# Iterated attention on leading rows followed by a routed mixture of experts

A Trainium2 kernel in raw Bass, and a series of changes to it. Each change is traced through the code, then its result is given.

The kernel runs iterated attention on the first 16 rows of each of 8 sequences, routes 4096 tokens to 4 of 32 experts each, and adds the expert and shared-expert results back into `x_sb`. Between routing and the expert loops, DVE builds one-hot matrices `hotr` and `hotj` for eight pair columns at a time, ACT and DVE scale `hotr` by pair codes, and PE accumulates their products in `bank[0]` to form the slot tables. Expert bodies then gather tokens through Pool, multiply on PE and scatter results to `pairs_dram`; a late loop handles the remaining shared-expert tiles, and SP stores `out` group by group. The SBUF areas `loopb`, `work`, `small` and `dn_w` are reused by successive phases. All order between engines comes from explicit semaphores, which each engine raises per piece of work and waits on by count.

## The inputs

The reference program's inputs, by name, type and shape:

~~~text
L0_attn_x: float32 [8, 512, 256]
L0_attn_qw: float32 [256, 256]
L0_attn_qb: float32 [256]
L0_attn_kw: float32 [256, 256]
L0_attn_vw: float32 [256, 256]
L0_attn_vb: float32 [256]
L0_attn_ow: float32 [256, 256]
L0_attn_ob: float32 [256]
L0_attn_lna_w: float32 [256]
L0_attn_lnb_w: float32 [256]
L0_attn_lnc_w: float32 [16]
L0_attn_lnd_w: float32 [16]
L0_attn_lqw: float32 [16, 16]
L0_attn_lqb: float32 [16]
L0_attn_lkw: float32 [16, 16]
L0_attn_lkb: float32 [16]
L0_attn_lvw: float32 [16, 16]
L0_attn_lvb: float32 [16]
L0_ffn_router_weight: float32 [32, 256]
L0_ffn_router_bias: float32 [32]
L0_ffn_gate_w: float32 [32, 128, 256]
L0_ffn_up_w: float32 [32, 128, 256]
L0_ffn_down_w: float32 [32, 256, 128]
L0_ffn_shared_gate_w: float32 [256, 256]
L0_ffn_shared_up_w: float32 [256, 256]
L0_ffn_shared_down_w: float32 [256, 256]
~~~

## The kernel

This version passes the check below. Parts that the changes do not touch are left out, as marked.

~~~python
from contextlib import ExitStack
import numpy as np
import concourse.bass as bass
from concourse import mybir
F32 = mybir.dt.float32
BF16 = mybir.dt.bfloat16
I32 = mybir.dt.int32
U16 = mybir.dt.uint16
U32 = mybir.dt.uint32
ALU = mybir.AluOpType
ACT = mybir.ActivationFunctionType
AX = mybir.AxisListType
P = 128
BATCH, CTX, D = 8, 512, 256
HEADS, HD = 16, 16
ROWS = 16
TOKENS = BATCH * CTX
TT = TOKENS // P
REST = (CTX - ROWS) // ROWS
E, I, TOPK = 32, 128, 4
GROUPS, GSIZE, TOPG = 4, 8, 2
PAIRS = TOKENS * TOPK
KC = D // P
EPS = 1e-5
MASKED = -1e30
ITERATIONS = 3
DIFF_LIMIT, DIFF_FACTOR = 0.01, 0.1
ROUTE_SCALE = 2.5
SLOT_TILES = 160
assert (PAIRS + E * (P - 1)) // P <= SLOT_TILES
GROUPS_OF_TILES = [(1, 9), (9, 17), (17, 25), (25, 32)]
POOL_GROUPS = [2, 3]
OUT_GROUPS = [(0, 1), (1, 9), (9, 17), (17, 25), (25, 28), (28, 30), (30, 32)]
LOADS = 8
CODE = 0x800
HOTS = 8
CODED = 5
N_MASKS = 20
N_CONSTS = 27
STEPS = 12
WEIGHT_PARTS = 2 * TOPK + 2
SHARED_AT = [10, 11]
EXPERTS_AT = [s for s in range(STEPS) if s not in SHARED_AT]
NEXP = len(EXPERTS_AT)
BODIES = SLOT_TILES // NEXP
LATE = TT - BODIES
RING = 5
LAG = 3
EIDS = 12
assert LATE % 2 == 0 and NEXP == 2 * RING
ATT_STEPS = 4 + 6 * ITERATIONS - 1 + 3
LOGIT_STEPS = [4 + 6 * it + 2 for it in range(ITERATIONS)]
TILES_AT = [0, 0, 8, 8, 8, 7] + [0] * (ATT_STEPS - 6)
ROUTED_AT = 5
assert sum(TILES_AT) == TT - 1 and TILES_AT[ROUTED_AT]
ROOTS = [1, 1, GROUPS_OF_TILES[0], GROUPS_OF_TILES[1], HEADS, GROUPS_OF_TILES[2], GROUPS_OF_TILES[3],
         *[HEADS] * ITERATIONS, 1]
ROW_PARTS = [("lna", D), ("lnb", D), ("ob", D), ("lqb", HD), ("lkb", HD), ("lvb", HD), ("lnc", HD),
             ("lnd", HD), ("bias", E)]
ROW_AT = {}
for _name, _n in ROW_PARTS:
    ROW_AT[_name] = (sum(n for _, n in ROW_PARTS[:len(ROW_AT)]), _n)
ROW_LEN = sum(n for _, n in ROW_PARTS)
def wait_count(eng, sem, body, per_body, offset, loop_from=1):
    if isinstance(body, int):
        if body * per_body + offset > 0:
            eng.wait_ge(sem, body * per_body + offset)
    else:
        assert loop_from * per_body + offset > 0
        eng.wait_ge(sem, body * per_body + offset)
def late_loop(eng, parts, first):
    def turn_of(turn):
        for i in range(2):
            for part, offset in parts:
                if not isinstance(turn, int) or 0 <= 2 * turn + i + offset < LATE:
                    part(turn, i + offset)
    first()
    turn_of(0)
    turn_of(1)
    with eng.Fori(2, LATE // 2 - 1) as turn:
        turn_of(turn)
    for turn in range(LATE // 2 - 1, LATE // 2 + 2):
        turn_of(turn)
def build_program(nc, x, qkvo, gate_up, down, sh_gate_up, sh_down, router, rows, cols, local, out,
                  tokens_dram, pairs_dram):
    ctx = ExitStack()
    with ctx:
        def sb(name, shape, dt=F32):
            return ctx.enter_context(nc.sbuf_tensor(name, shape, dt))
        def sem(name):
            return ctx.enter_context(nc.semaphore(name))
        bank = [ctx.enter_context(nc.psum_tensor(f"bank{i}", [P, 512], F32)) for i in range(8)]
# ... lines 93 to 110 left out
        pair_at = sb("pair_at", [P, SLOT_TILES], I32)
        tok_at = sb("tok_at", [P, SLOT_TILES + RING], I32)
        eids = sb("eids", [1, BODIES, EIDS], I32)
        def row(name):
            a, n = ROW_AT[name]
            return row_sb[:, a:a + n]
        scratch = sb("scratch", [P, 4 * TOPK * D])
        def piece(k, n=1):
            return scratch[:, k * TT * E:(k + n) * TT * E]
        sc3 = piece(0).rearrange("p (t e) -> p t e", e=E)
        sel = piece(1)
        hot_b = piece(2, 2).bitcast(BF16).rearrange("p (k t e) -> p k t e", k=TOPK, e=E)
        load4 = gu_w[:, 0:2 * LOADS].rearrange("p (s e) c i -> p s (e c i)", s=LOADS
                                               ).rearrange("p s (k d) -> p s k d", k=TOPK)
        work = sb("work", [P, 3, TT * E])
        small = sb("small", [P, 7, TT * GROUPS])
        idxf = sb("idxf", [P, TT, TOPK])
        e_row = sb("e_row", [P, 8, E])
        code_u = sb("code_u", [P, TT * TOPK], U16)
        lower = sb("lower", [P, P], BF16)
        ones_b = sb("ones_b", [P, P], BF16)
        iota_b = sb("iota_b", [P, SLOT_TILES, HOTS], BF16)
        iota_e = sb("iota_e", [P, E])
        iota_g = sb("iota_g", [P, GROUPS])
        iota_p = sb("iota_p", [P, 2])
        ecol = sb("ecol", [P, 4])
        loopb = sb("loopb", [P, 22 * D])
        def lb(k, n=1):
            return loopb[:, k * D:(k + n) * D]
        xg = lb(0, RING).rearrange("p (r d) -> p r d", d=D)
        more = work[:, 1:3, :].rearrange("p a n -> p (a n)")
        yb = [lb(5 + k) for k in range(RING)] + [more[:, k * D:(k + 1) * D] for k in range(NEXP - RING)]
        xs = lb(10, 2).rearrange("p (r d) -> p r d", d=D)
        xT = lb(12, 2).rearrange("p (r c t) -> p r c t", r=2, c=KC)
        silu = lb(14).rearrange("p (r i) -> p r i", r=2)
        hid = lb(15).rearrange("p (r i) -> p r i", r=2)
        hidT = lb(16).rearrange("p (r i) -> p r i", r=2)
        late_x = scratch[:, 0:LATE * D].rearrange("p (t d) -> p t d", t=LATE)
        late_silu = lb(0, 2).rearrange("p (r n) -> p r n", r=2)
        late_up = lb(2, 2).rearrange("p (r n) -> p r n", r=2)
        late_h = lb(17, 2).rearrange("p (r n) -> p r n", r=2)
        late_hidT = lb(19, 2).rearrange("p (r m t) -> p r m t", r=2, m=2)
        late_out = [lb(4), lb(21)]
        hotr = lb(0, 4).bitcast(BF16).rearrange("p (b r h) -> p b r h", b=2, h=HOTS)
        hotj = lb(11, 5).bitcast(BF16).rearrange("p (b j h) -> p b j h", b=2, h=HOTS)
        code_f = lb(16)[:, 0:TT * TOPK]
        top8 = dn_w[:, 18, :].rearrange("p (t j) -> p t j", j=8)
        idx8 = dn_w[:, 19, :].bitcast(U32).rearrange("p (t j) -> p t j", j=8)
        slots = lb(7, 4)
        slot_f = slots[:, 0:TT * TOPK].rearrange("p (t k) -> p t k", k=TOPK)
        slot_i = slots[:, P:4 * P].bitcast(I32).rearrange("p (m n) -> p m n", m=3)
        slot_b = slots[:, 4 * P:5 * P].bitcast(BF16).rearrange("p (m n) -> p m n", m=2)
        table_out = sb("table_out", [P, 1])
        stage_g = sb("stage_g", [P, NEXP], I32)
        stage_s = sb("stage_s", [P, NEXP], I32)
        att_mem = dn_w[:, 0:16, :].rearrange("p e d -> p (e d)")
        att_mem_b = dn_w[:, 16:18, :].rearrange("p e d -> p (e d)")
        w4 = att_mem[:, 0:8 * D].rearrange("p (m c n) -> p m c n", m=4, c=KC)
        head_mask = sb("head_mask", [P, HEADS // 2])
        quad_mask = sb("quad_mask", [P, 4])
        batch_mask = sb("batch_mask", [P, 2, ROWS])
        spread = att_mem_b[:, 0:4 * P].rearrange("p (g a t) -> p g a t", g=4, a=4)
        local_sb = sb("local_sb", [P, 3, HD])
# ... lines 174 to 263 left out
        def _(sp):
            sp.dma_start(x_sb[:, 0, :], x[:, 0:ROWS, :]).then_inc(att_x_in, 16)
            sp.dma_start(row_sb[:, :], rows.to_broadcast([P, ROW_LEN])).then_inc(small_in, 16)
            sp.dma_start(rt_w[:, :, :], router).then_inc(small_in, 16)
            for g, (a, b) in enumerate(GROUPS_OF_TILES):
                sp.dma_start(x_sb[:, a:b, :].rearrange("p j d -> p (j d)"),
                             x_rest[:, :, (a - 1) * D:(b - 1) * D]).then_inc(x_in[g], 16)
            for n, t in enumerate(tile_order):
                if n == TT - 1:
                    for m in range(4):
                        e = slice(8 * m, 8 * m + 8)
                        sp.dma_start(gu_w[:, e], gate_up[:, e]).then_inc(expert_w_in, 16)
                    sp.dma_start(sgu_w[:, :, :, :], sh_gate_up).then_inc(expert_w_in, 16)
                    sp.dma_start(sdn_w[:, :, :], sh_down).then_inc(expert_w_in, 16)
                sp.wait_ge(xn_ready, n + 1)
                sp.dma_start(tok_tiles[:, t, :], xn[:, n % 4, :]).then_inc(tok_stored[n % 4], 16)
            sp.wait_ge(hot_ready, 2)
            for m in range(4):
                e = slice(8 * m, 8 * m + 8)
                sp.dma_start(dn_w[:, e], down[:, e]).then_inc(expert_w_in, 16)
            for s in range(4):
                sp.wait_ge(tok_stored[s], 16 * (TT // 4))
            sp.wait_ge(tables_ready, 1)
            sp.dma_start(xs[:, 0, :], tok_tiles[:, 0, :]).then_inc(shared_in, 16)
            sp.wait_ge(weights_made, 1)
            sp.dma_start(late_x[:, :, :].rearrange("p t d -> p (t d)"),
                         tok_tiles[:, TT - LATE:TT, :].rearrange("p t d -> p (t d)")).then_inc(late_in, 16)
            with sp.Fori(1, BODIES) as body:
                sp.wait_ge(x_turned, body * STEPS)
                sp.dma_start(xs[:, 0, :], tok_tiles[:, bass.ds(body, 1), :].rearrange("p a d -> p (a d)")
                             ).then_inc(shared_in, 16)
            for k in range(NEXP):
                sp.wait_ge(scattered[k], 16 * BODIES)
            def store(a, b):
                if b == 1:
                    sp.dma_start(out[:, 0:ROWS, :], x_sb[:, 0, :]).then_inc(stored, 16)
                else:
                    sp.dma_start(out_rest[:, :, (a - 1) * D:(b - 1) * D],
                                 x_sb[:, a:b, :].rearrange("p j d -> p (j d)")).then_inc(stored, 16)
            for t in range(TT):
                if t >= LOADS:
                    sp.wait_ge(tile_summed, t - LOADS + 1)
                sp.dma_start(load4[:, t % LOADS].rearrange("p k d -> p (k d)"), pair_tiles[:, t, :]
                             ).then_inc(pairs_in[t % LOADS], 16)
                for a, b in OUT_GROUPS:
                    if b == t - LOADS + 1:
                        store(a, b)
            for a, b in OUT_GROUPS:
                if b > TT - LOADS:
                    sp.wait_ge(tile_summed, b)
                    store(a, b)
            sp.wait_ge(stored, 16 * len(OUT_GROUPS))
        @block.gpsimd
        def _(pool):
            made = [0]
            def const(ins):
                made[0] += 1
                ins.then_inc(consts_made, 1)
                pool.wait_ge(consts_made, made[0])
            const(pool.memset(half[:, :], -0.5))
            const(pool.memset(ident[:, :], 0.0))
            const(pool.affine_select(ident[:, :], ident[:, :], [[-1, P]], ALU.not_equal, 1.0, base=0,
                                     channel_multiplier=1))
            rstds = [0]
            def inverse_root(what):
                rstds[0] += 1
                pool.wait_ge(var_ready, rstds[0])
                if what == HEADS:
                    pool.tensor_tensor(hst[:, 3, :], hst[:, 2, :], half[:, 0:HEADS], ALU.pow).then_inc(rstd_ready, 1)
                else:
                    a, b = (0, 1) if what == 1 else what
                    pool.tensor_tensor(rstd[:, a:b], var_e[:, a:b], half[:, a:b], ALU.pow).then_inc(rstd_ready, 1)
# ... lines 336 to 339 left out
                const(pool.affine_select(mask[:, :], mask[:, :], [[-width, n]], ALU.is_ge, 0.0, base=0,
                                         channel_multiplier=1))
                const(pool.affine_select(mask[:, :], mask[:, :], [[width, n]], ALU.is_ge, 0.0, base=width - 1,
                                         channel_multiplier=-1))
            inverse_root(ROOTS[0])
            const(pool.memset(batch_mask[:, :, :], 0.0))
            for g in range(4):
                q = batch_mask[32 * g:32 * g + 32]
                const(pool.affine_select(q[:, 0, :], q[:, 0, :], [[0, ROWS]], ALU.is_ge, MASKED, base=ROWS - 1,
                                         channel_multiplier=-1))
                const(pool.affine_select(q[:, 1, :], q[:, 1, :], [[0, ROWS]], ALU.is_ge, MASKED, base=-ROWS,
                                         channel_multiplier=1))
            assert made[0] == N_MASKS
            inverse_root(ROOTS[1])
            const(pool.iota(iota_b[:, :, :], [[1, SLOT_TILES], [0, HOTS]], base=0, channel_multiplier=0,
                            allow_small_or_imprecise_dtypes=True))
            const(pool.iota(iota_e[:, :], [[1, E]], base=0, channel_multiplier=0,
                            allow_small_or_imprecise_dtypes=True))
            const(pool.iota(iota_g[:, :], [[1, GROUPS]], base=0, channel_multiplier=0,
                            allow_small_or_imprecise_dtypes=True))
            const(pool.iota(iota_p[:, :], [[P, 2]], base=0, channel_multiplier=1,
                            allow_small_or_imprecise_dtypes=True))
            const(pool.iota(code_u[:, :], [[1, TT * TOPK]], base=CODE, channel_multiplier=TT * TOPK,
                            allow_small_or_imprecise_dtypes=True))
            const(pool.affine_select(lower[:, :], ones_b[:, :], [[1, P]], ALU.is_gt, 0.0, base=0,
                                     channel_multiplier=-1))
            const(pool.memset(tok_at[:, SLOT_TILES:], 0))
            assert made[0] == N_CONSTS
            for what in ROOTS[2:]:
                inverse_root(what)
# ... lines 370 to 384 left out
            def gather(k, index):
                pool.indirect_dma_start(out=xg[:, k, :], out_offset=None, in_=tokens_dram,
                                        in_offset=bass.IndirectOffsetOnAxis(ap=index, axis=0)
                                        ).then_inc(gathered[k], 16)
            for k in range(RING):
                gather(k, tok_at[:, k:k + 1])
            def wait_before_dma(sem_, body, per_body, offset):
                wait_count(pool, sem_, body, per_body, offset)
                if not isinstance(body, int):
                    pool.sem_inc(pool_seq, 1)
            def scatter(body, u):
                back, column = divmod(u, NEXP)
                if column % RING == 0:
                    wait_before_dma(pairs_staged, body, 2, 2 * back + column // RING + 1)
                wait_before_dma(y_ready, body, STEPS, back * STEPS + EXPERTS_AT[column] + 1)
                pool.indirect_dma_start(out=pairs_dram,
                                        out_offset=bass.IndirectOffsetOnAxis(ap=stage_s[:, column:column + 1], axis=0),
                                        in_=yb[column], in_offset=None, bounds_check=PAIRS - 1,
                                        oob_is_err=False).then_inc(scattered[column], 16)
            def body_of(body, first, last):
                for u, step in enumerate(EXPERTS_AT):
                    k = u % RING
# ... lines 407 to 419 left out
            def late_input(turn, i):
                wait_count(pool, late_turned, turn, 2, i - 1, 2)
                src = late_x[:, 2 * turn + i, :] if isinstance(turn, int) else (
                    late_x[:, bass.ds(turn * 2 + i, 1), :].rearrange("p a d -> p (a d)"))
                pool.tensor_copy(xs[:, i % 2, :], src).then_inc(late_ready, 1)
            def late_gating(turn, i):
                wait_count(pool, late_gated, turn, 2, i + 1, 2)
                wait_count(pool, late_hturned, turn, 2, i - 1, 2)
                pool.tensor_tensor(late_h[:, i % 2], late_silu[:, i % 2], late_up[:, i % 2], ALU.mult
                                   ).then_inc(late_hid, 1)
            def late_add(turn, i):
                wait_count(pool, late_y, turn, 2, i + 1, 2)
                if isinstance(turn, int):
                    xt = x_sb[:, TT - LATE + 2 * turn + i, :]
                else:
                    xt = x_sb[:, bass.ds(turn * 2 + (TT - LATE + i), 1), :].rearrange("p a d -> p (a d)")
                pool.tensor_tensor(xt, xt, late_out[i % 2], ALU.add).then_inc(late_added, 1)
# ... lines 437 to 441 left out
        def _(act):
# ... lines 443 to 445 left out
            def normalise(n, t):
                if n >= 4:
                    act.wait_ge(tok_stored[n % 4], 16 * (n // 4))
                    act.wait_ge(xn_turned, n - 3)
                act.activation(xn[:, n % 4, :], x_sb[:, t, :], ACT.Identity, bias=shift[:, t:t + 1],
                               scale=rstd[:, t:t + 1]).then_inc(xn_ready, 1)
            def keep_turned(n):
                act.wait_ge(xn_turned, n + 1)
                if n >= 2:
                    act.wait_ge(logits_done, n - 1)
                act.activation(xnT[:, n % 2], turn_ps[n % 2], ACT.Copy).then_inc(xnT_ready, 1)
            def scores(a, b):
                for h in range(2):
                    lo, hi = max(a, 16 * h), min(b, 16 * h + 16)
                    if lo < hi:
                        act.activation(sc3[:, lo:hi, :], logit_ps[h][:, (lo - 16 * h) * E:(hi - 16 * h) * E]
                                       .rearrange("p (t e) -> p t e", e=E), ACT.Sigmoid).then_inc(scores_done, 1)
            def load_table(function):
                act.activation(table_out[:, :], half[:, 0:1], function)
            act.wait_ge(consts_made, 1)
            n = exps = 0
            for step, tiles in enumerate(TILES_AT):
# ... lines 468 to 481 left out
                if step in LOGIT_STEPS:
                    act.wait_ge(att_exp, 2 * exps + 1)
                    act.activation(prob, prob, ACT.Exp, scale=float(HD) ** -0.5).then_inc(att_exp, 1)
                    exps += 1
                if step + 1 in LOGIT_STEPS:
                    act.wait_ge(att_pe, step + 1)
                    act.activation(at_T[:, :, :].rearrange("p c t -> p (c t)"), att_ps[1][:, 0:D], ACT.Copy
                                   ).then_inc(att_ready, 1)
                if step - 1 in LOGIT_STEPS:
                    act.wait_ge(att_pe, step + 1)
                    act.activation(probT[:, :, :].rearrange("p j t -> p (j t)"), att_ps[3][:, :], ACT.Copy
                                   ).then_inc(att_ready, 1)
            load_table(ACT.Sigmoid)
            act.wait_ge(norm_ready, len(GROUPS_OF_TILES) + 1)
            normalise(n, 0)
            keep_turned(n)
            act.wait_ge(logits_done, TT)
            scores(0, 1)
            load_table(ACT.Silu)
            act.activation(code_f[:, :], code_u[:, :].bitcast(BF16), ACT.Copy).then_inc(codes_kept, 1)
            act.wait_ge(codes_kept, 1)
            def code_pairs(i):
                for b in range(2):
                    act.wait_ge(rows_hot, i * 2 + b + 1)
                    for h in range(CODED):
                        if isinstance(i, int):
                            scale = code_f[:, b * HOTS + h:b * HOTS + h + 1]
                        else:
                            scale = code_f[:, bass.ds(i * (2 * HOTS) + (b * HOTS + h), 1)]
                        ins = act.activation(hotr[:, b, :, h], hotr[:, b, :, h], ACT.Copy, scale=scale)
                    ins.then_inc(pairs_coded, 1)
            code_pairs(0)
            with act.Fori(1, TT * TOPK // (2 * HOTS)) as i:
                code_pairs(i)
            def keep_x(body, step):
                wait_count(act, x_turned, body, STEPS, step + 1)
                wait_count(act, gu_done, body, STEPS, step - 1)
                act.activation(xT[:, step % 2], turn_ps[step % 2], ACT.Copy).then_inc(xT_ready, 1)
            def gate(body, step):
                wait_count(act, gu_done, body, STEPS, step + 1)
                wait_count(act, hid_ready, body, STEPS, step - 1)
                act.activation(silu[:, step % 2], bank[2 + step % 2][:, 0:I], ACT.Silu).then_inc(silu_done, 1)
            def stage_tokens(body, h):
                for k in range(RING):
                    wait_count(act, gathered[k], body, 16 * 2, 16 * h if not isinstance(body, int) or body else 0)
                at, first = h * RING, body * NEXP + h * RING
                act.activation(stage_g[:, at:at + RING], tok_at[:, bass.ds(first + RING, RING)], ACT.Copy
                               ).then_inc(tokens_staged, 1)
            def stage_pairs(body, h):
                for k in range(RING):
                    wait_count(act, scattered[h * RING + k], body, 16, 0)
                at, first = h * RING, body * NEXP + h * RING
                act.activation(stage_s[:, at:at + RING], pair_at[:, bass.ds(first, RING)], ACT.Copy
                               ).then_inc(pairs_staged, 1)
            def body_of(body, last):
                for step in range(STEPS):
                    gate(body, step)
# ... lines 539 to 555 left out
            def late_keep_x(turn, i):
                wait_count(act, late_turned, turn, 2, i + 1, 2)
                wait_count(act, late_gu, turn, 2, i - 1, 2)
                act.activation(xT[:, i % 2], turn_ps[i % 2], ACT.Copy).then_inc(late_xT, 1)
            def late_gate(turn, i):
                wait_count(act, late_gu, turn, 2, i + 1, 2)
                wait_count(act, late_hid, turn, 2, i - 1, 2)
                gu = bank[2 + i % 2][:, :].rearrange("p (m k i) -> p m k i", m=2, k=2)
                act.activation(late_silu[:, i % 2].rearrange("p (m i) -> p m i", m=2), gu[:, :, 0, :], ACT.Silu)
                act.activation(late_up[:, i % 2].rearrange("p (m i) -> p m i", m=2), gu[:, :, 1, :], ACT.Copy
                               ).then_inc(late_gated, 1)
            def late_keep_hid(turn, i):
                wait_count(act, late_hturned, turn, 2, i + 1, 2)
                wait_count(act, late_down, turn, 2, i - 1, 2)
                act.activation(late_hidT[:, i % 2].rearrange("p m t -> p (m t)"), bank[4 + i % 2][:, 0:2 * P], ACT.Copy
                               ).then_inc(late_hT, 1)
            def late_keep_y(turn, i):
                wait_count(act, late_down, turn, 2, i + 1, 2)
                wait_count(act, late_added, turn, 2, i - 1, 2)
                act.activation(late_out[i % 2], bank[6 + i % 2][:, 0:D], ACT.Copy).then_inc(late_y, 1)
            act.wait_ge(gu_done, BODIES * STEPS)
            late_loop(act, [(late_gate, 0), (late_keep_x, 1), (late_keep_hid, -1), (late_keep_y, -2)],
                      first=lambda: late_keep_x(0, 0))
        @block.tensor
        def _(pe):
            pe.wait_ge(consts_made, 3)
            pe.wait_ge(small_in, 32)
            def turn(n):
                pe.wait_ge(xn_ready, n + 1)
                if n >= 2:
                    pe.wait_ge(xnT_ready, n - 1)
                for c in range(KC):
                    ins = pe.transpose(turn_ps[n % 2][:, c, :], xn[:, n % 4, c * P:(c + 1) * P], ident[:, :])
                ins.then_inc(xn_turned, 1)
            def logits(n, t):
                pe.wait_ge(xnT_ready, n + 1)
                o = logit_ps[t // 16][:, (t % 16) * E:(t % 16 + 1) * E]
                for c in range(KC):
                    ins = pe.matmul(o, xnT[:, n % 2, c, :], rt_w[:, c, :], start=(c == 0), stop=(c == KC - 1),
                                    skip_group_check=True)
                ins.then_inc(logits_done, 1)
# ... lines 597 to 678 left out
            ins.then_inc(att_pe, 1)
            assert step[0] == ATT_STEPS
            turn(TT - 1)
            logits(TT - 1, 0)
            for ready, parts in ((1, [(1, 16), (16, TT)]), (2, [(0, 1)])):
                pe.wait_ge(hot_ready, ready)
                for m, mat in enumerate((lower, ones_b)):
                    for a, b in parts:
                        for k in range(TOPK):
                            ins = pe.matmul(bank[4 + 2 * m + a // 16][:, (a % 16) * E:((b - 1) % 16 + 1) * E], mat[:, :],
                                            hot_b[:, k, a:b, :].rearrange("p t e -> p (t e)"),
                                            start=(k == 0), stop=(k == TOPK - 1), skip_group_check=True)
            ins.then_inc(counts_done, 1)
            turns = TT * TOPK // (2 * HOTS)
            def codes(i, first=False, last=False):
                for b in range(2):
                    pe.wait_ge(pairs_hot, i * 2 + b + 1)
                    pe.wait_ge(pairs_coded, i * 2 + b + 1)
                    for h in range(HOTS):
                        ins = pe.matmul(bank[0][:, 0:SLOT_TILES], hotr[:, b, :, h], hotj[:, b, :, h],
                                        start=(first and b == h == 0), stop=(last and b == 1 and h == HOTS - 1))
                    ins.then_inc(pairs_used, 1)
            codes(0, first=True)
            with pe.Fori(1, turns - 1) as i:
                codes(i)
            codes(turns - 1, last=True)
            pe.wait_ge(ecol_ready, 1)
            for c in range(2):
                ins = pe.matmul(bank[1][0:1, c * P:(c + 1) * P], ecol[:, c:c + 1], ident[:, :], start=True, stop=True)
            ins.then_inc(eid_turned, 1)
            pe.wait_ge(tables_ready, 1)
            pe.wait_ge(expert_w_in, 160)
            def turn_x(body, step):
                s = step % STEPS
                if s in SHARED_AT:
                    src = xs[:, 0, :]
                    wait_count(pe, shared_in, body, 16, 16 * (step // STEPS + 1))
                else:
                    u = EXPERTS_AT.index(s) + step // STEPS * NEXP
                    src = xg[:, u % RING, :]
# ... lines 719 to 734 left out
            def turn_hid(body, step):
                wait_count(pe, hid_ready, body, STEPS, step + 1)
                wait_count(pe, hidT_ready, body, STEPS, step - 1)
                pe.transpose(bank[4 + step % 2][:, 0:P], hid[:, step % 2], ident[:, :]).then_inc(hid_turned, 1)
            def down_of(body, step, eid):
                wait_count(pe, hidT_ready, body, STEPS, step + 1)
                wait_count(pe, y_ready, body, STEPS, step - 1)
                if eid is None:
                    w = sdn_w[:, SHARED_AT.index(step % STEPS), :]
                else:
                    w = dn_w[:, bass.ds(eid, 1), :].rearrange("p a d -> p (a d)")
                pe.matmul(bank[6 + step % 2][:, 0:D], hidT[:, step % 2], w, start=True, stop=True).then_inc(y_done, 1)
            def body_of(body, first, last):
                src = (eids[0:1, body, 0:NEXP] if isinstance(body, int)
                       else eids[0:1, bass.ds(body, 1), 0:NEXP].rearrange("p a n -> p (a n)"))
# ... lines 750 to 770 left out
            def late_turn(turn, i):
                wait_count(pe, late_ready, turn, 2, i + 1, 2)
                wait_count(pe, late_xT, turn, 2, i - 1, 2)
                for c in range(KC):
                    ins = pe.transpose(turn_ps[i % 2][:, c, :], xs[:, i % 2, c * P:(c + 1) * P], ident[:, :])
                ins.then_inc(late_turned, 1)
            def late_gate_up(turn, i):
                wait_count(pe, late_xT, turn, 2, i + 1, 2)
                wait_count(pe, late_gated, turn, 2, i - 1, 2)
                for m in range(2):
                    for c in range(KC):
                        ins = pe.matmul(bank[2 + i % 2][:, m * 2 * I:(m + 1) * 2 * I], xT[:, i % 2, c, :],
                                        sgu_w[:, m, c, :], start=(c == 0), stop=(c == KC - 1))
                ins.then_inc(late_gu, 1)
            def late_turn_hid(turn, i):
                wait_count(pe, late_hid, turn, 2, i + 1, 2)
                wait_count(pe, late_hT, turn, 2, i - 1, 2)
                for m in range(2):
                    ins = pe.transpose(bank[4 + i % 2][:, m * P:(m + 1) * P], late_h[:, i % 2, m * P:(m + 1) * P],
                                       ident[:, :])
                ins.then_inc(late_hturned, 1)
            def late_down_of(turn, i):
                wait_count(pe, late_hT, turn, 2, i + 1, 2)
                wait_count(pe, late_y, turn, 2, i - 1, 2)
                for m in range(2):
                    ins = pe.matmul(bank[6 + i % 2][:, 0:D], late_hidT[:, i % 2, m, :], sdn_w[:, m, :],
                                    start=(m == 0), stop=(m == 1))
                ins.then_inc(late_down, 1)
# ... lines 799 to 805 left out
        def _(dve):
            done = [0]
            def seq(ins):
                done[0] += 1
                ins.then_inc(dve_seq, 1)
                dve.wait_ge(dve_seq, done[0])
            roots = [0]
            def root():
                roots[0] += 1
                dve.wait_ge(rstd_ready, roots[0])
            def ask_root(a, b):
                dve.tensor_scalar(var_e[:, a:b], mv[:, a:b, 1:2].rearrange("p t a -> p (t a)"), EPS, None, ALU.add
                                  ).then_inc(var_ready, 1)
            def shifts(a, b):
                root()
                dve.scalar_tensor_tensor(shift[:, a:b], mv[:, a:b, 0:1].rearrange("p t a -> p (t a)"), -1.0,
                                         rstd[:, a:b], ALU.mult, ALU.mult).then_inc(norm_ready, 1)
            def statistics(g):
                a, b = GROUPS_OF_TILES[g]
# ... lines 825 to 837 left out
            def route(a, b):
                n = b - a
                TG = n * GROUPS
                dve.wait_ge(scores_done, 3 if a == 0 else 2)
                dve.wait_ge(consts_made, N_CONSTS)
                sel_ab = sel[:, a * E:b * E]
# ... lines 844 to 862 left out
                def groups(k):
                    return small[:, k, 0:TG].rearrange("p (t g) -> p t g", g=GROUPS)
# ... lines 865 to 900 left out
            def fill(parts):
                for _ in range(parts):
                    next(others, None)
            pes, exps = [0], [0]
            def to_pe(ins):
                ins.then_inc(att_ready, 1)
            def from_pe():
                pes[0] += 1
                dve.wait_ge(att_pe, pes[0])
            def by_scalar():
                pes[0] += 1
            dve.wait_ge(att_x_in, 16)
            x0 = x_sb[:, 0, :]
            def centred(dst, src):
                seq(dve.bn_stats(stats[:, 0, :], src))
                seq(dve.bn_aggr(mv[:, 0, :], stats[:, 0, :]))
                ask_root(0, 1)
                root()
                seq(dve.tensor_scalar(dst, src, mv[:, 0, 0:1], rstd[:, 0:1], ALU.subtract, ALU.mult))
            centred(at_c, x0)
            centred(at_d, at_c)
            dve.wait_ge(small_in, 32)
            dve.wait_ge(consts_made, N_MASKS)
            dve.wait_ge(attw_in, 48)
            centre = hst[:, 5, 0:4]
# ... lines 926 to 952 left out
            def heads(ap):
                return ap.rearrange("p (h d) -> p h d", d=HD)
            def per_head(ap):
                return ap.unsqueeze(2).to_broadcast([P, HEADS, HD])
            def per_dim(ap):
                return ap.unsqueeze(1).to_broadcast([P, HEADS, HD])
            def head_norm(dst, ps, bias, weight, fill_wait):
                seq(dve.tensor_tensor(heads(at_c), heads(ps), per_dim(row(bias)), ALU.add))
                seq(dve.tensor_tensor(at_d, at_c, at_c, ALU.mult))
                seq(dve.tensor_reduce(hst[:, 0, :], heads(at_d), AX.X, ALU.add))
                dve.tensor_scalar(hst[:, 2, :], hst[:, 0, :], 1.0 / HD, EPS, ALU.mult, ALU.add).then_inc(var_ready, 1)
                fill_wait()
                root()
                seq(dve.tensor_tensor(heads(at_c), heads(at_c), per_head(hst[:, 3, :]), ALU.mult))
                return dve.tensor_tensor(heads(dst), heads(at_c), per_dim(row(weight)), ALU.mult)
# ... lines 968 to 983 left out
            def per_row(ap):
                return ap.unsqueeze(2).to_broadcast([P, HEADS, 32])
# ... lines 986 to 1066 left out
            for h in range(2):
                seq(dve.tensor_tensor(pos3[:, 16 * h:16 * h + 16, :],
                                      bank[4 + h][:, :].rearrange("p (t e) -> p t e", e=E),
                                      before_et[:, :, 16 * h:16 * h + 16].rearrange("p e t -> p t e"), ALU.add))
            dve.sem_inc(places_ready, 1)
            for k in range(TOPK):
                mine = cnt.rearrange("p (t e) -> p t e", e=E)
                if k < TOPK // 2:
                    seq(dve.tensor_tensor(mine, hot_b[:, k], pos3, ALU.mult))
                else:
                    mine = work[:, k - 1, :].rearrange("p (t e) -> p t e", e=E)
                    dve.wait_ge(places_hot, k - TOPK // 2 + 1)
                seq(dve.tensor_reduce(slot_f[:, :, k:k + 1], mine, AX.X, ALU.add))
            seq(dve.tensor_copy(slot_i[:, 0, :], slot_f[:, :, :].rearrange("p t k -> p (t k)")))
            seq(dve.tensor_scalar(slot_i[:, 1, :], slot_i[:, 0, :], P - 1, None, ALU.bitwise_and))
            seq(dve.tensor_scalar(slot_i[:, 2, :], slot_i[:, 0, :], 7, None, ALU.arith_shift_right))
            seq(dve.tensor_copy(slot_b[:, :, :], slot_i[:, 1:3, :]))
            codes_b = code_u[:, :].bitcast(BF16)
            def hot_pairs(i, first=False):
                for b in range(2):
                    if not first:
                        dve.wait_ge(pairs_used, i * 2 + b - 1)
                    g = (slice(b * HOTS, b * HOTS + HOTS) if first else bass.ds(i * (2 * HOTS) + b * HOTS, HOTS))
                    def by(column, n):
                        return column.unsqueeze(1).to_broadcast([P, n, HOTS])
                    dve.tensor_tensor(hotr[:, b], iota_b[:, 0:P, :], by(slot_b[:, 0, g], P), ALU.is_equal
                                      ).then_inc(rows_hot, 1)
                    dve.tensor_tensor(hotj[:, b], iota_b[:, :, :], by(slot_b[:, 1, g], SLOT_TILES), ALU.is_equal)
                    dve.wait_ge(rows_hot, i * 2 + b + 1)
                    mine = slice(b * HOTS + CODED, b * HOTS + HOTS) if first else (
                        bass.ds(i * (2 * HOTS) + b * HOTS + CODED, HOTS - CODED))
                    dve.tensor_tensor(hotr[:, b, :, CODED:HOTS], hotr[:, b, :, CODED:HOTS],
                                      codes_b[:, mine].unsqueeze(1).to_broadcast([P, P, HOTS - CODED]), ALU.mult
                                      ).then_inc(pairs_hot, 1)
            hot_pairs(0, first=True)
            with dve.Fori(1, TT * TOPK // (2 * HOTS)) as i:
                hot_pairs(i)
            dve.wait_ge(pairs_used, TT * TOPK // HOTS)
            code_i = work[:, 0, 0:SLOT_TILES].bitcast(I32)
            pair_0 = work[:, 1, 0:SLOT_TILES].bitcast(I32)
            seq(dve.tensor_scalar(code_i, bank[0][:, 0:SLOT_TILES].bitcast(I32), 16, None, ALU.arith_shift_right))
            seq(dve.tensor_scalar(pair_at[:, :], code_i, float(-CODE), None, ALU.add))
            seq(dve.tensor_scalar(pair_0, pair_at[:, :], 0.0, None, ALU.max))
            seq(dve.tensor_scalar(tok_at[:, 0:SLOT_TILES], pair_0, 2, None, ALU.arith_shift_right))
            dve.wait_ge(eid_turned, 1)
            dve.tensor_copy(eids[0:1, :, 0:NEXP], bank[1][0:1, 0:SLOT_TILES].rearrange("p (b n) -> p b n", n=NEXP)
                            ).then_inc(tables_ready, 1)
            sum4 = small[:, 6, 0:TT]
            hot_score = cnt.rearrange("p (t e) -> p t e", e=E)
            def weights(part):
                k, reduce = divmod(part, 2)
                if k < TOPK and not reduce:
                    seq(dve.tensor_tensor(hot_score, hot_b[:, k], sc3, ALU.mult))
                elif k < TOPK:
# ... lines 1121 to 1130 left out
            def hidden(body, step):
                wait_count(dve, silu_done, body, STEPS, step + 1)
                wait_count(dve, hid_turned, body, STEPS, step - 1)
                dve.tensor_tensor(hid[:, step % 2], silu[:, step % 2], bank[2 + step % 2][:, I:2 * I], ALU.mult
                                  ).then_inc(hid_ready, 1)
            def keep_hid(body, step):
                wait_count(dve, hid_turned, body, STEPS, step + 1)
                wait_count(dve, y_done, body, STEPS, step - 1)
                dve.tensor_copy(hidT[:, step % 2], bank[4 + step % 2][:, 0:P]).then_inc(hidT_ready, 1)
            def keep_y(body, step):
                s = step % STEPS
# ... lines 1142 to 1151 left out
                else:
                    u = EXPERTS_AT.index(s)
                    wait_count(dve, scattered[u], body, 16, 16 * (step // STEPS))
                    dve.tensor_copy(yb[u], ps).then_inc(y_ready, 1)
            def body_of(body, first):
                for step in range(STEPS):
                    hidden(body, step)
                    if not (first and step < 1):
                        keep_hid(body, step - 1)
                    if not (first and step < 2):
                        keep_y(body, step - 2)
                    if first and 1 <= step <= WEIGHT_PARTS:
                        weights(step - 1)
# ... lines 1165 to 1170 left out
            for t in range(0, TT, 2):
                for k in range(TOPK):
                    for tile in (t, t + 1):
                        if k == 0:
                            dve.wait_ge(pairs_in[tile % LOADS], 16 * (tile // LOADS + 1))
                            if tile >= TT - LATE:
                                dve.wait_ge(late_added, tile - (TT - LATE) + 1)
                        else:
                            dve.wait_ge(added, t * (TOPK - 1) + (k - 1) * 2 + tile - t + 1)
                        ins = dve.scalar_tensor_tensor(x_sb[:, tile, :], load4[:, tile % LOADS, k, :],
                                                       wts[:, tile, k:k + 1], x_sb[:, tile, :], ALU.mult, ALU.add)
                        ins.then_inc(added if k < TOPK - 1 else tile_summed, 1)
def kernel(**inputs):
    import concourse.bacc as bacc
    from concourse.bass_utils import run_bass_kernel_spmd
    a = {n.replace("L0_attn_", "").replace("L0_ffn_", ""): np.asarray(v) for n, v in inputs.items()}
    def chunked(w):
        w = w.reshape(*w.shape[:-2], -1, P, w.shape[-1])
        return np.ascontiguousarray(np.moveaxis(w, -2, 0))
# ... lines 1190 to 1193 left out
    arrays = {
# ... lines 1195 to 1203 left out
        "in_local": np.ascontiguousarray(
            np.stack([np.tile(a[n].T, (P // HD, 1)) for n in ("lqw", "lkw", "lvw")], axis=1)),
    }
    nc = bacc.Bacc("TRN2", target_bir_lowering=False, num_devices=1)
    args = [nc.dram_tensor(n, v.shape, mybir.dt.from_np(v.dtype), kind="ExternalInput").ap()
            for n, v in arrays.items()]
    out = nc.dram_tensor("out", (BATCH, CTX, D), F32, kind="ExternalOutput").ap()
    tokens_dram = nc.dram_tensor("tokens_dram", (TOKENS, D), F32).ap()
    pairs_dram = nc.dram_tensor("pairs_dram", (PAIRS, D), F32).ap()
# ... lines 1213 to 1216 left out
~~~

## The check

Each version is built for the chip and then run in the instruction-level simulator with its race detector on. The run must end, and the outputs must be finite and agree with the reference within bounds. A version can fail by a data race (a PSUM bank conflict among them), a semaphore race, a deadlock, NaN or inf, wrong values, a read of memory that it has not written, or a refusal by the build. The simulator fills memory that was never written with NaN and refuses most reads of bytes that still belong to an earlier tile.

## Change 1, to the kernel above

~~~diff
--- before.py
+++ after.py
@@ -126,6 +126,7 @@
         small = sb("small", [P, 7, TT * GROUPS])
         idxf = sb("idxf", [P, TT, TOPK])
         e_row = sb("e_row", [P, 8, E])
+        code_f = small[:, 0, :]
         code_u = sb("code_u", [P, TT * TOPK], U16)
         lower = sb("lower", [P, P], BF16)
         ones_b = sb("ones_b", [P, P], BF16)
@@ -153,7 +154,6 @@
         late_out = [lb(4), lb(21)]
         hotr = lb(0, 4).bitcast(BF16).rearrange("p (b r h) -> p b r h", b=2, h=HOTS)
         hotj = lb(11, 5).bitcast(BF16).rearrange("p (b j h) -> p b j h", b=2, h=HOTS)
-        code_f = lb(16)[:, 0:TT * TOPK]
         top8 = dn_w[:, 18, :].rearrange("p (t j) -> p t j", j=8)
         idx8 = dn_w[:, 19, :].bitcast(U32).rearrange("p (t j) -> p t j", j=8)
         slots = lb(7, 4)
~~~

The change moves `code_f`, the float copy of the pair codes, from `lb(16)` to `small[:, 0, :]`. Two things are to be checked: whether every use that `route` makes of plane 0 of `small` through `groups` is ordered before the ACT copy that fills `code_f`, and whether nothing else writes that plane until the last `code_pairs` scaling has read it.

`small[:, 0, :]` has TT * GROUPS = 128 columns, as many as `code_u`. In `route`, `groups(k)` is `small[:, k, 0:TG]`, so k = 0 names the front of the same plane. Tile 0 is handled alone, as PE's parts `(2, [(0, 1)])` show, so TG is 4 and the shared columns are 0 to 3. That call starts after `dve.wait_ge(scores_done, 3 if a == 0 else 2)`. ACT raises this count in `scores(0, 1)`, then issues `load_table(ACT.Silu)` and the copy into `code_f`, with no wait on DVE between. Its next wait on DVE is `rows_hot` in `code_pairs`, behind the copy.

One count therefore releases DVE's routing while ACT goes straight on to the copy. The Trainium skill's architecture page says engines run in parallel and synchronize only through semaphores. Codes may replace group values, or group values the codes of tile 0.

At the second place, `sum4` is plane 6, and `hot_pairs` writes `hotr` and `hotj` in `loopb`. The unordered writes to plane 0 of `small` are a data race.

Verdict: it fails with a data race.

Result: the version failed with a data race.

~~~text
RaceCondition: Single-core race (core 0)
WRITE(small) without proper synchronization with prior op WRITE(small) which is Activation instruction #83, but this WRITE is only synchronized with Activation instructions through #81.
Prior Instruction I-977 : ACT Activation out=[dt.float32@small_set:[[896, 128], [1, 128]]] in=[dt.bfloat16@code_u_set:[[128, 128], [1, 128]], 0, 1, 0] func=ActivationFunctionType.Copy  update:S[codes_kept]++1
Current Instruction I-3737 : DVE TensorTensor wait:S[dve_seq]>=84 out=[dt.float32@small_set:[[896, 128], [1, 4]]] in=[dt.float32@work_set+2048:[[3072, 128], [1, 4]], dt.float32@work_set+2060:[[3072, 128], [1, 4]]] op=AluOpType.add  update:S[dve_seq]++1
~~~

## Change 2, to the kernel above

~~~diff
--- before.py
+++ after.py
@@ -34,6 +34,7 @@
 LOADS = 8
 CODE = 0x800
 HOTS = 8
+HOTBUFS = 4
 CODED = 5
 N_MASKS = 20
 N_CONSTS = 27
@@ -151,8 +152,11 @@
         late_h = lb(17, 2).rearrange("p (r n) -> p r n", r=2)
         late_hidT = lb(19, 2).rearrange("p (r m t) -> p r m t", r=2, m=2)
         late_out = [lb(4), lb(21)]
-        hotr = lb(0, 4).bitcast(BF16).rearrange("p (b r h) -> p b r h", b=2, h=HOTS)
-        hotj = lb(11, 5).bitcast(BF16).rearrange("p (b j h) -> p b j h", b=2, h=HOTS)
+        hotr = [area[:, k * D * 2:(k + 1) * D * 2].bitcast(BF16).rearrange("p (r h) -> p r h", h=HOTS)
+                for area in (lb(0, 4), lb(17, 4)) for k in range(2)]
+        hotj = [area[:, k * SLOT_TILES * 4:(k + 1) * SLOT_TILES * 4].bitcast(BF16)
+                .rearrange("p (j h) -> p j h", h=HOTS)
+                for area in (lb(11, 5), work[:, 0:2, :].rearrange("p a n -> p (a n)")) for k in range(2)]
         code_f = lb(16)[:, 0:TT * TOPK]
         top8 = dn_w[:, 18, :].rearrange("p (t j) -> p t j", j=8)
         idx8 = dn_w[:, 19, :].bitcast(U32).rearrange("p (t j) -> p t j", j=8)
@@ -507,11 +511,11 @@
                         if isinstance(i, int):
                             scale = code_f[:, b * HOTS + h:b * HOTS + h + 1]
                         else:
-                            scale = code_f[:, bass.ds(i * (2 * HOTS) + (b * HOTS + h), 1)]
-                        ins = act.activation(hotr[:, b, :, h], hotr[:, b, :, h], ACT.Copy, scale=scale)
+                            scale = code_f[:, bass.ds(i * (HOTBUFS * HOTS) + (b * HOTS + h), 1)]
+                        ins = act.activation(hotr[b][:, :, h], hotr[b][:, :, h], ACT.Copy, scale=scale)
                     ins.then_inc(pairs_coded, 1)
             code_pairs(0)
-            with act.Fori(1, TT * TOPK // (2 * HOTS)) as i:
+            with act.Fori(1, TT * TOPK // (HOTBUFS * HOTS)) as i:
                 code_pairs(i)
             def keep_x(body, step):
                 wait_count(act, x_turned, body, STEPS, step + 1)
@@ -689,14 +693,15 @@
                                             hot_b[:, k, a:b, :].rearrange("p t e -> p (t e)"),
                                             start=(k == 0), stop=(k == TOPK - 1), skip_group_check=True)
             ins.then_inc(counts_done, 1)
-            turns = TT * TOPK // (2 * HOTS)
+            turns = TT * TOPK // (HOTBUFS * HOTS)
             def codes(i, first=False, last=False):
-                for b in range(2):
-                    pe.wait_ge(pairs_hot, i * 2 + b + 1)
-                    pe.wait_ge(pairs_coded, i * 2 + b + 1)
+                for b in range(HOTBUFS):
+                    pe.wait_ge(pairs_hot, i * HOTBUFS + b + 1)
+                    pe.wait_ge(pairs_coded, i * HOTBUFS + b + 1)
                     for h in range(HOTS):
-                        ins = pe.matmul(bank[0][:, 0:SLOT_TILES], hotr[:, b, :, h], hotj[:, b, :, h],
-                                        start=(first and b == h == 0), stop=(last and b == 1 and h == HOTS - 1))
+                        ins = pe.matmul(bank[0][:, 0:SLOT_TILES], hotr[b][:, :, h], hotj[b][:, :, h],
+                                        start=(first and b == h == 0),
+                                        stop=(last and b == HOTBUFS - 1 and h == HOTS - 1))
                     ins.then_inc(pairs_used, 1)
             codes(0, first=True)
             with pe.Fori(1, turns - 1) as i:
@@ -1083,23 +1088,22 @@
             seq(dve.tensor_copy(slot_b[:, :, :], slot_i[:, 1:3, :]))
             codes_b = code_u[:, :].bitcast(BF16)
             def hot_pairs(i, first=False):
-                for b in range(2):
+                for b in range(HOTBUFS):
                     if not first:
-                        dve.wait_ge(pairs_used, i * 2 + b - 1)
-                    g = (slice(b * HOTS, b * HOTS + HOTS) if first else bass.ds(i * (2 * HOTS) + b * HOTS, HOTS))
-                    def by(column, n):
-                        return column.unsqueeze(1).to_broadcast([P, n, HOTS])
-                    dve.tensor_tensor(hotr[:, b], iota_b[:, 0:P, :], by(slot_b[:, 0, g], P), ALU.is_equal
+                        dve.wait_ge(pairs_used, i * HOTBUFS + b - (HOTBUFS - 1))
+                    def by(columns, h, n):
+                        at = b * HOTS + h
+                        columns = (columns[:, at:(b + 1) * HOTS] if first
+                                   else columns[:, bass.ds(i * (HOTBUFS * HOTS) + at, HOTS - h)])
+                        return columns.unsqueeze(1).to_broadcast([P, n, HOTS - h])
+                    dve.tensor_tensor(hotr[b], iota_b[:, 0:P, :], by(slot_b[:, 0], 0, P), ALU.is_equal
                                       ).then_inc(rows_hot, 1)
-                    dve.tensor_tensor(hotj[:, b], iota_b[:, :, :], by(slot_b[:, 1, g], SLOT_TILES), ALU.is_equal)
-                    dve.wait_ge(rows_hot, i * 2 + b + 1)
-                    mine = slice(b * HOTS + CODED, b * HOTS + HOTS) if first else (
-                        bass.ds(i * (2 * HOTS) + b * HOTS + CODED, HOTS - CODED))
-                    dve.tensor_tensor(hotr[:, b, :, CODED:HOTS], hotr[:, b, :, CODED:HOTS],
-                                      codes_b[:, mine].unsqueeze(1).to_broadcast([P, P, HOTS - CODED]), ALU.mult
-                                      ).then_inc(pairs_hot, 1)
+                    dve.tensor_tensor(hotj[b], iota_b[:, :, :], by(slot_b[:, 1], 0, SLOT_TILES), ALU.is_equal)
+                    dve.wait_ge(rows_hot, i * HOTBUFS + b + 1)
+                    dve.tensor_tensor(hotr[b][:, :, CODED:HOTS], hotr[b][:, :, CODED:HOTS], by(codes_b, CODED, P),
+                                      ALU.mult).then_inc(pairs_hot, 1)
             hot_pairs(0, first=True)
-            with dve.Fori(1, TT * TOPK // (2 * HOTS)) as i:
+            with dve.Fori(1, TT * TOPK // (HOTBUFS * HOTS)) as i:
                 hot_pairs(i)
             dve.wait_ge(pairs_used, TT * TOPK // HOTS)
             code_i = work[:, 0, 0:SLOT_TILES].bitcast(I32)
~~~

The change replaces the two-deep `hotr` and `hotj` with lists of `HOTBUFS` buffers, the new ones in `lb(17, 4)` and `work`, and rewrites the loops that use them. Two things are to be checked: whether `code_pairs` scales every buffer and raises `pairs_coded` to each count that `codes` waits for, and whether `lb(17, 4)` and `work[:, 0:2, :]` hold no live data during these loops.

`code_pairs` still runs `for b in range(2)` with `act.wait_ge(rows_hot, i * 2 + b + 1)`. DVE's `hot_pairs(0, first=True)` now fills four buffers without waiting on `pairs_used` and raises `rows_hot` to 4. ACT at i = 1, b = 0 waits for 3, the count of `hotr[2]` in turn 0, and then scales `hotr[0]`. The refill of `hotr[0]` raises count 5. ACT thus reads columns that its own turn 0 wrote, with no semaphore between that write and this read, and multiplies by a second code where a fresh one-hot belongs. This is a data race on `loopb`.

The counts are also short: 4 turns of 2 raise `pairs_coded` to 8, while `codes` waits up to 16. That stall lies later, because PE's wait for 3 in turn 0 is served by the misplaced scaling itself.

At the second place, `lb(17, 4)` holds `late_h` and `late_hidT`, used only behind `gu_done` at 192. `work[:, 1, :]` is reduced under `seq` before `slot_b` exists. That memory is free; the scaling loop is what breaks.

Verdict: it fails with a data race.

Result: the version failed with a data race.

~~~text
RaceCondition: Single-core race (core 0)
READ(loopb) without proper synchronization with prior op WRITE(loopb) which is Activation instruction #84, but this READ is only synchronized with Activation instructions through #83.
Prior Instruction I-980 : ACT Activation wait:S[rows_hot]>=1 out=[dt.bfloat16@loopb_set:[[11264, 128], [8, 128]]] in=[dt.bfloat16@loopb_set:[[11264, 128], [8, 128]], 0, dt.float32@loopb_set+4096:[[5632, 128], [1, 1]], 0] func=ActivationFunctionType.Copy 
Current Instruction I-1009 : ACT Activation out=[dt.bfloat16@loopb_set:[[11264, 128], [8, 128]]] in=[dt.bfloat16@loopb_set:[[11264, 128], [8, 128]], 0, dt.float32@loopb_set:R[Activation_tmp_1007][[5632, 128], [1, 1]], 0] func=ActivationFunctionType.Copy 
~~~

## Change 3, to the kernel above

~~~diff
--- before.py
+++ after.py
@@ -34,6 +34,7 @@
 LOADS = 8
 CODE = 0x800
 HOTS = 8
+HOTBUFS = 4
 CODED = 5
 N_MASKS = 20
 N_CONSTS = 27
@@ -151,8 +152,11 @@
         late_h = lb(17, 2).rearrange("p (r n) -> p r n", r=2)
         late_hidT = lb(19, 2).rearrange("p (r m t) -> p r m t", r=2, m=2)
         late_out = [lb(4), lb(21)]
-        hotr = lb(0, 4).bitcast(BF16).rearrange("p (b r h) -> p b r h", b=2, h=HOTS)
-        hotj = lb(11, 5).bitcast(BF16).rearrange("p (b j h) -> p b j h", b=2, h=HOTS)
+        hotr = [area[:, k * D * 2:(k + 1) * D * 2].bitcast(BF16).rearrange("p (r h) -> p r h", h=HOTS)
+                for area in (lb(0, 4), lb(17, 4)) for k in range(2)]
+        hotj = [area[:, k * SLOT_TILES * 4:(k + 1) * SLOT_TILES * 4].bitcast(BF16)
+                .rearrange("p (j h) -> p j h", h=HOTS)
+                for area in (lb(11, 5), work[:, 0:2, :].rearrange("p a n -> p (a n)")) for k in range(2)]
         code_f = lb(16)[:, 0:TT * TOPK]
         top8 = dn_w[:, 18, :].rearrange("p (t j) -> p t j", j=8)
         idx8 = dn_w[:, 19, :].bitcast(U32).rearrange("p (t j) -> p t j", j=8)
@@ -501,17 +505,17 @@
             act.activation(code_f[:, :], code_u[:, :].bitcast(BF16), ACT.Copy).then_inc(codes_kept, 1)
             act.wait_ge(codes_kept, 1)
             def code_pairs(i):
-                for b in range(2):
-                    act.wait_ge(rows_hot, i * 2 + b + 1)
+                for b in range(HOTBUFS):
+                    act.wait_ge(rows_hot, i * HOTBUFS + b + 1)
                     for h in range(CODED):
                         if isinstance(i, int):
                             scale = code_f[:, b * HOTS + h:b * HOTS + h + 1]
                         else:
-                            scale = code_f[:, bass.ds(i * (2 * HOTS) + (b * HOTS + h), 1)]
-                        ins = act.activation(hotr[:, b, :, h], hotr[:, b, :, h], ACT.Copy, scale=scale)
+                            scale = code_f[:, bass.ds(i * (HOTBUFS * HOTS) + (b * HOTS + h), 1)]
+                        ins = act.activation(hotr[b][:, :, h], hotr[b][:, :, h], ACT.Copy, scale=scale)
                     ins.then_inc(pairs_coded, 1)
             code_pairs(0)
-            with act.Fori(1, TT * TOPK // (2 * HOTS)) as i:
+            with act.Fori(1, TT * TOPK // (HOTBUFS * HOTS)) as i:
                 code_pairs(i)
             def keep_x(body, step):
                 wait_count(act, x_turned, body, STEPS, step + 1)
@@ -689,14 +693,15 @@
                                             hot_b[:, k, a:b, :].rearrange("p t e -> p (t e)"),
                                             start=(k == 0), stop=(k == TOPK - 1), skip_group_check=True)
             ins.then_inc(counts_done, 1)
-            turns = TT * TOPK // (2 * HOTS)
+            turns = TT * TOPK // (HOTBUFS * HOTS)
             def codes(i, first=False, last=False):
-                for b in range(2):
-                    pe.wait_ge(pairs_hot, i * 2 + b + 1)
-                    pe.wait_ge(pairs_coded, i * 2 + b + 1)
+                for b in range(HOTBUFS):
+                    pe.wait_ge(pairs_hot, i * HOTBUFS + b + 1)
+                    pe.wait_ge(pairs_coded, i * HOTBUFS + b + 1)
                     for h in range(HOTS):
-                        ins = pe.matmul(bank[0][:, 0:SLOT_TILES], hotr[:, b, :, h], hotj[:, b, :, h],
-                                        start=(first and b == h == 0), stop=(last and b == 1 and h == HOTS - 1))
+                        ins = pe.matmul(bank[0][:, 0:SLOT_TILES], hotr[b][:, :, h], hotj[b][:, :, h],
+                                        start=(first and b == h == 0),
+                                        stop=(last and b == HOTBUFS - 1 and h == HOTS - 1))
                     ins.then_inc(pairs_used, 1)
             codes(0, first=True)
             with pe.Fori(1, turns - 1) as i:
@@ -1083,23 +1088,22 @@
             seq(dve.tensor_copy(slot_b[:, :, :], slot_i[:, 1:3, :]))
             codes_b = code_u[:, :].bitcast(BF16)
             def hot_pairs(i, first=False):
-                for b in range(2):
+                for b in range(HOTBUFS):
                     if not first:
-                        dve.wait_ge(pairs_used, i * 2 + b - 1)
-                    g = (slice(b * HOTS, b * HOTS + HOTS) if first else bass.ds(i * (2 * HOTS) + b * HOTS, HOTS))
-                    def by(column, n):
-                        return column.unsqueeze(1).to_broadcast([P, n, HOTS])
-                    dve.tensor_tensor(hotr[:, b], iota_b[:, 0:P, :], by(slot_b[:, 0, g], P), ALU.is_equal
+                        dve.wait_ge(pairs_used, i * HOTBUFS + b - (HOTBUFS - 1))
+                    def by(columns, h, n):
+                        at = b * HOTS + h
+                        columns = (columns[:, at:(b + 1) * HOTS] if first
+                                   else columns[:, bass.ds(i * (HOTBUFS * HOTS) + at, HOTS - h)])
+                        return columns.unsqueeze(1).to_broadcast([P, n, HOTS - h])
+                    dve.tensor_tensor(hotr[b], iota_b[:, 0:P, :], by(slot_b[:, 0], 0, P), ALU.is_equal
                                       ).then_inc(rows_hot, 1)
-                    dve.tensor_tensor(hotj[:, b], iota_b[:, :, :], by(slot_b[:, 1, g], SLOT_TILES), ALU.is_equal)
-                    dve.wait_ge(rows_hot, i * 2 + b + 1)
-                    mine = slice(b * HOTS + CODED, b * HOTS + HOTS) if first else (
-                        bass.ds(i * (2 * HOTS) + b * HOTS + CODED, HOTS - CODED))
-                    dve.tensor_tensor(hotr[:, b, :, CODED:HOTS], hotr[:, b, :, CODED:HOTS],
-                                      codes_b[:, mine].unsqueeze(1).to_broadcast([P, P, HOTS - CODED]), ALU.mult
-                                      ).then_inc(pairs_hot, 1)
+                    dve.tensor_tensor(hotj[b], iota_b[:, :, :], by(slot_b[:, 1], 0, SLOT_TILES), ALU.is_equal)
+                    dve.wait_ge(rows_hot, i * HOTBUFS + b + 1)
+                    dve.tensor_tensor(hotr[b][:, :, CODED:HOTS], hotr[b][:, :, CODED:HOTS], by(codes_b, CODED, P),
+                                      ALU.mult).then_inc(pairs_hot, 1)
             hot_pairs(0, first=True)
-            with dve.Fori(1, TT * TOPK // (2 * HOTS)) as i:
+            with dve.Fori(1, TT * TOPK // (HOTBUFS * HOTS)) as i:
                 hot_pairs(i)
             dve.wait_ge(pairs_used, TT * TOPK // HOTS)
             code_i = work[:, 0, 0:SLOT_TILES].bitcast(I32)
~~~

The change makes `hotr` and `hotj` lists of `HOTBUFS` buffers, the new ones in `lb(17, 4)` and `work`, and steps ACT, PE and DVE through four per turn. Two things are to be checked: whether `lb(17, 4)` and `work[:, 0:2, :]` hold no live data during these loops, and whether the `rows_hot`, `pairs_hot`, `pairs_coded` and `pairs_used` counts match the buffer each wait protects.

Each `hotr` buffer is 128 * 8 bf16, or 512 floats, so `lb(17, 4)` holds two. Its later views, `late_h` and `late_hidT`, come into use behind ACT's wait for `gu_done` at 192. `code_f` at `lb(16)` and `slots` at `lb(7, 4)` lie outside. The new `hotj` buffers take 640 floats each, columns 0 to 1279 of `work`. The reductions over `cnt` and over `work[:, k - 1, :]`, the latter after `places_hot`, finish under `seq` before `slot_b` is made. `code_i`, `pair_0` and later the `yb` pieces in `more` are written by DVE, after its wait for `pairs_used` at 16. The memory is free throughout.

There are 128 // 32 = 4 turns of 4 buffers, so 16 counts on each semaphore. ACT scales buffer b of turn i at `rows_hot` 4i + b + 1, the count its fill raises. PE reads it once `pairs_hot` and `pairs_coded` both stand at 4i + b + 1. DVE refills it at `pairs_used` 4i + b - 3, which is PE's count for the same buffer in turn i - 1. PE's 1 + 2 + 1 turns give the 16 that DVE finally waits for. Each wait guards its own buffer.

Verdict: it passes the check.

Result: the version passed the check.
